# A change to a kernel

A Trainium2 kernel in raw Bass. Each change is traced through the code before it is run; then its result is given, and at the end why.

## The inputs

From the reference program:

~~~python
kernel_name = 'mk_macaron_d1_jaxref_r8_0ead74'
~~~

The reference program's inputs, by name, type and shape:

~~~text
L0_attn_x: float32 [32, 256, 128]
L0_attn_W_in: float32 [772, 128]
L0_attn_conv_w: float32 [512, 4]
L0_attn_conv_b: float32 [512]
L0_attn_dt_bias: float32 [4]
L0_attn_A_log: float32 [4]
L0_attn_Dskip: float32 [4]
L0_attn_norm_w: float32 [256]
L0_attn_W_out: float32 [128, 256]
L0_attn_ln_g: float32 [128]
L0_attn_ln_b: float32 [128]
L0_ffn_Wr: float32 [128, 8]
L0_ffn_br: float32 [8]
L0_ffn_W1: float32 [8, 128, 256]
L0_ffn_b1: float32 [8, 256]
L0_ffn_W2: float32 [8, 256, 128]
L0_ffn_b2: float32 [8, 128]
~~~

## The kernel

This version passes the check below. Parts that the changes do not touch are left out, as marked.

~~~python
from contextlib import ExitStack
from itertools import chain
import concourse.bass as bass
from concourse import mybir
ALU = mybir.AluOpType
ACT = mybir.ActivationFunctionType
AX = mybir.AxisListType
F32 = mybir.dt.float32
BF16 = mybir.dt.bfloat16
I32 = mybir.dt.int32
ENGINE = mybir.EngineType
P = 128
D = 128
D_INNER = 256
NHEADS = 4
HEADDIM = D_INNER // NHEADS
NSTATE = 128
D_CONV = 4
# ... lines 19 to 24 left out
TW = BW * CH
# ... lines 26 to 29 left out
NB = -(-ROWS_BOUND // RING) * RING
GROUPS = NB // GROUP
ROUNDS = NB // RING
ZCOL, XCOL, DTCOL = 0, D_INNER, 2 * D_INNER + 2 * NSTATE
# ... lines 34 to 36 left out
class Chain:
    def __init__(self, eng, sem, base):
        self.eng, self.sem, self.base, self.k = eng, sem, base, 0
    def mark(self, ins):
        ins.then_inc(self.sem, 1)
        self.k += 1
    def settle(self):
        self.eng.wait_ge(self.sem, self.base + self.k)
# ... lines 45 to 48 left out
def advance(side, pieces=1):
    for _ in range(pieces):
        next(side, None)
def alternate(a, b):
    live = [a, b]
    while live:
        for chain_ in list(live):
            if next(chain_, live) is live:
                live.remove(chain_)
            else:
                yield
def finish(side):
    for _ in side:
        pass
RSQRT_STEPS = 12
DISPATCH_STEPS = 2 * TW + 1 + RSQRT_STEPS + 30
MIX0_STEPS = 3 * TW + 2 * RSQRT_STEPS + 17
SCAN_STEPS = 2 * BW + 1 + RSQRT_STEPS
COMBINE_STEPS = TW
def build_program(nc, x, w_in_t, conv_w, conv_b, dt_bias, a_log, dskip, norm_w, w_out_t,
                  ln_g, ln_b, wr, br, w1, b1, w2, b2, out):
    n_seq = x.shape[0]
    NT = n_seq * SEQ // P
    NW = NT // TW
# ... lines 73 to 79 left out
    with ExitStack() as ctx:
# ... lines 81 to 100 left out
        aneg_sb = sb("aneg_sb", [P, NHEADS])
# ... lines 102 to 111 left out
        stats = sb("stats", [P, TW, 6])
        mv = sb("mv", [P, TW, 2])
# ... lines 114 to 130 left out
        xn = sb("xn", [P, 2, TW, D])
# ... lines 132 to 150 left out
        gate = sb("gate", [P, 2, 2, TW])
# ... lines 152 to 157 left out
        yg = sb("yg", [P, 2, TW, D])
# ... lines 159 to 191 left out
        weights_loaded = sem("weights_loaded")
# ... lines 193 to 196 left out
        fixed_act = sem("fixed_act")
        b2_split = sem("b2_split")
        w1_stored = sem("w1_stored")
        b2_ready = sem("b2_ready")
# ... lines 201 to 203 left out
        x_loaded = sem("x_loaded")
# ... lines 205 to 213 left out
        d_plan = per_pass("d_plan")
# ... lines 215 to 226 left out
        c_x = per_pass("c_x")
        out_stored = sem("out_stored")
        m_chain = sem("m_chain")
# ... lines 230 to 241 left out
        m_csr = sem("m_csr")
# ... lines 243 to 264 left out
        WEIGHT_DMAS = 15
        POOL_CONSTS = 10
        def router_ready(eng):
            eng.wait_ge(router_loaded, 16 * 2)
            eng.wait_ge(pool_consts, POOL_CONSTS)
        def consts_ready(eng):
            eng.wait_ge(weights_loaded, 16 * WEIGHT_DMAS)
            eng.wait_ge(pool_consts, POOL_CONSTS)
            eng.wait_ge(fixed_dve, 3)
            eng.wait_ge(fixed_act, 1)
        def step_past(eng, marker):
            eng.sem_inc(marker, 1)
        def expert_of(eng, p, b):
            return nc.values_load(block_expert[0:1, p, b:b + 1], engines=[eng], min_val=0, max_val=NEXP - 1,
                                  skip_runtime_bounds_check_because="the routing's minimum keeps it in 0 to NEXP - 1")
        T_BANKS, H_BANKS, Y_BANKS = ((0,), (0, 1)), (2, 3), ((4,), (4, 5))
        PROJECT_BANKS = (1, 5, 7)
        PROJECT_TILES = [("xBC", i, q) for q in range(2) for i in range(4)] + [("z", m, q) for q in range(2) for m in range(2)]
        def decay_view(s):
# ... lines 284 to 300 stand in the diff
            for k in range(LOOP_TO, NW - 1):
                step(k)
            last_steps()
        block = ctx.enter_context(nc.Block())
        @block.sync
        def _(sp):
            def load_x(v):
                sp.dma_start(X[:, bass.ds(v * TW, TW), :], x_rows[:, bass.ds(v * TW, TW), :]).then_inc(x_loaded, 16)
            load_x(0)
# ... lines 310 to 312 left out
            loads = [
# ... lines 314 to 316 left out
                (dtb_sb[:], dt_bias.partition_broadcast(P)), (aneg_sb[:], a_log.partition_broadcast(P)),
# ... lines 318 to 321 left out
            ]
            assert len(loads) == WEIGHT_DMAS
            for dst, src in loads:
# ... lines 325 to 331 stand in the diff
                    sp.dma_start(rows[:, a:a + k, :], zero[:, 0:k, :]).then_inc(sorted_zeroed[p], 16)
# ... lines 333 to 339 stand in the diff
                sp.dma_start(b2_parts[i:i + 1].rearrange("p e d -> p (e d)"), b2_part[i][:]).then_inc(b2_ready, 16)
            def wait_sp(semaphore, value):
                wait_past(sp, semaphore, value)
# ... lines 343 to 347 left out
            def load(p, g, experts):
                s = g % IN_FLIGHT
                sp.dma_start(xb[:, GROUP * s:GROUP * s + GROUP, :], rows_of(sorted_in[p], g)).then_inc(xb_loaded[p][s], 16)
                for a, e in enumerate(experts):
# ... lines 352 to 356 left out
            def sources_ready(v, p):
                wait_sp(d_plan[p], v + 1)
                wait_sp(scattered[p], 256 * (v + 1))
            def first_loads(v, p):
                sources_ready(v, p)
                for g in range(IN_FLIGHT):
                    load(p, g, experts_of(p, g))
            def store_decays(w):
                wait_sp(cs_loaded, 16 * w)
                wait_sp(m_csr, w + 1)
                sp.dma_start(cs_dram, cs_r[:]).then_inc(cs_stored, 16)
            def spread_decays(w):
                wait_sp(cs_stored, 16 * (w + 1))
                sp.dma_start(csb[:].rearrange("p c k l -> p (c k l)"),
                             cs_dram.rearrange("r l -> (r l)").partition_broadcast(P)).then_inc(cs_loaded, 16)
            def store_out(w, p, combines):
                wait_sp(c_x[p], TW * combines)
                sp.dma_start(out_rows[:, bass.ds(w * TW, TW), :],
                             X[:, bass.ds(w * TW, TW), :]).then_inc(out_stored, 16)
            def experts(v, p, next_v, w=None):
                if w is not None:
                    store_decays(w)
                wait_sp(gathered[p], 256 * v)
                coming = experts_of(p, IN_FLIGHT)
                for g in range(GROUPS):
# ... lines 382 to 386 left out
                    if g == 1 and w is not None:
                        spread_decays(w)
# ... lines 389 to 392 left out
                    elif next_v is not None:
                        load(1 - p, ahead - GROUPS, coming)
                        if ahead + 1 < GROUPS + IN_FLIGHT:
                            coming = experts_of(1 - p, ahead + 1 - GROUPS)
# ... lines 397 to 424 stand in the diff
            pool.memset(wr_pad[:], 0.0).then_inc(pool_fill, 1)
            pool.memset(yg[:], 0.0).then_inc(pool_fill, 1)
            pool.memset(ident[:], 0.0).then_inc(pool_consts, 1)
# ... lines 428 to 451 left out
            def scatter(v, p):
                pool.wait_ge(d_plan[p], v + 1)
                pool.wait_ge(sorted_zeroed[p], 16 * -(-NB // (2 * TW)))
                wait_past(pool, e_T[p], v * NB)
                step_past(pool, pool_past)
                for k in range(2):
                    for i in range(TW):
                        pool.indirect_dma_start(
                            out=sorted_in[p], out_offset=bass.IndirectOffsetOnAxis(ap=idx[:, p, k, i:i + 1], axis=0),
                            in_=xn[:, p, i, :], in_offset=None).then_inc(scattered[p], 16)
            def gather(v, p, other):
# ... lines 463 to 469 stand in the diff
                        pool.indirect_dma_start(
                            out=yg[:, k, i, :], out_offset=None, in_=sorted_out[p],
# ... lines 472 to 492 stand in the diff
                for half in range(2):
                    act.wait_ge(d_T[p], 2 * v + half + 1)
                    act.activation(xnT[:, 512 * half:512 * half + 512], bank[6][:], ACT.Copy).then_inc(d_xT[p], 1)
                    yield
                act.wait_ge(d_margin[p], v + 1)
                act.activation(ex[:], dm[:], ACT.Exp).then_inc(d_exp[p], 1)
                yield
            def prepare(v):
                for half in range(2):
                    act.wait_ge(m_T, 2 * v + half + 1)
                    act.activation(unT[:, 512 * half:512 * half + 512], bank[6][:], ACT.Identity,
                                   bias=lnb_sb[:], scale=lng_sb[:]).then_inc(m_uT, 1)
                    yield
                act.wait_ge(m_abs, v + 1)
                act.activation(dte[:], dta[:], ACT.Exp, scale=-1.0).then_inc(m_exp, 1)
                yield
                act.wait_ge(m_one, v + 1)
                act.activation(dtl[:], dtu[:], ACT.Ln).then_inc(m_log, 1)
                yield
                act.wait_ge(m_csT, v + 1)
                wait_past(act, cs_stored, 16 * v)
                act.activation(cs_r[:], bank[7][0:CH * BW * NHEADS, 0:P], ACT.Copy).then_inc(m_csr, 1)
            def experts(v, p, done, side, at, second=iter(()), second_at=()):
# ... lines 516 to 532 left out
                for b in range(NB):
# ... lines 534 to 536 left out
                    advance(side, at.count(b))
                    advance(second, second_at.count(b))
                finish(second)
                finish(side)
            def project(w):
                def newest(k):
# ... lines 543 to 546 left out
                    act.activation(acc[:, k % 3, :], bank[PROJECT_BANKS[k % 3]][:], ACT.Identity,
                                   bias=conv_b_sb[:, i:i + 1],
                                   scale=conv_w_sb[:, i, D_CONV - 1:D_CONV]).then_inc(p_acc, 1)
# ... lines 550 to 567 left out
            def mixer(w, side):
                def decays(j):
# ... lines 570 to 572 left out
                    first, second = decay_view(decay[:, j % 2, :])
                    for h in range(NHEADS):
                        act.activation(first[:, h, :].rearrange("p (c l) -> p c l", c=CH),
                                       csb[:, :, j * NHEADS + h, :], ACT.Exp,
                                       bias=ncs_t[:, 0, j, h:h + 1]).then_inc(b_decay, 1)
                    for h in range(NHEADS):
                        act.activation(second[:, h, :], csb[:, 1, j * NHEADS + h, :], ACT.Exp,
# ... lines 580 to 587 left out
                advance(side)
                decays(0)
                advance(side)
                wait_past(act, b_x, TW * w)
                for j in range(BW):
                    if j + 1 < BW:
                        decays(j + 1)
                    square(j)
                    if j >= 1:
# ... lines 597 to 638 stand in the diff
                    if half == 1:
                        pe.wait_ge(d_xT[p], 2 * v + 1)
                    pe.wait_ge(d_xn[p], TW * v + 4 * half + 4)
                    for i in range(4):
                        mm = pe.transpose(bank[6][:, P * i:P * i + P], xn[:, p, 4 * half + i, :], ident[:])
# ... lines 644 to 656 left out
            def prepare(v, used):
# ... lines 658 to 685 left out
            def experts(v, p, done, side, at, second=iter(()), second_at=()):
                t_banks, y_banks = T_BANKS[p], Y_BANKS[p]
                pe.wait_ge(d_plan[p], v + 1)
# ... lines 689 to 737 left out
            def project(w, done):
                banks_free(done)
                pe.wait_ge(m_csr, w + 1)
                for n, (what, i, q) in enumerate(PROJECT_TILES):
                    if n >= 3 and PROJECT_TILES[n - 3][0] == "xBC":
                        pe.wait_ge(p_tap, 8 * w + n - 2)
                    elif n >= 3:
                        pe.wait_ge(p_zs, 4 * w + n - 10)
                    first, ready = (XCOL, p_xbc) if what == "xBC" else (ZCOL, p_z)
                    pe.matmul(bank[PROJECT_BANKS[n % 3]][:], w_in_sb[:, first + P * i:first + P * i + P],
                              unT[:, 512 * q:512 * q + 512], start=True, stop=True).then_inc(ready, 1)
                    yield
            def mixer(w, done, side):
# ... lines 751 to 763 left out
                def outputs(j):
                    pe.wait_ge(b_mix, 2 * (BW * w + j + 1))
                    wait_past(pe, b_yz, BW * w + j - 1)
                    first, second = decay_view(decay[:, j % 2, :])
                    for h in range(NHEADS):
                        a = HEADDIM * (h % 2)
                        o = bank[2 + j % 2][a:a + HEADDIM, SEQ * (h // 2):SEQ * (h // 2) + SEQ]
                        pe.matmul(o, xdt[:, j % 2, 0, h, :], first[:, h, :], start=True, stop=False)
# ... lines 772 to 789 left out
                advance(side)
                sources(0)
                advance(side)
                sources(1)
                advance(side)
                outputs(0)
                for j in range(BW):
                    if j + 2 < BW:
                        sources(j + 2)
                    if j + 1 < BW:
                        outputs(j + 1)
                    project_out(j)
# ... lines 802 to 836 stand in the diff
                v, i, h, t, yi = (b[:] for b in bufs)
                y = yi.bitcast(F32)
                yield from ch.link(dve.tensor_scalar(i, v.bitcast(I32), 1, None, ALU.logical_shift_right))
                yield from ch.link(dve.tensor_scalar(yi, i, -1.0, float(MAGIC), ALU.mult, ALU.add))
                yield from ch.link(dve.tensor_scalar(h, v, -0.5, None, ALU.mult))
                for _ in range(3):
                    yield from ch.link(dve.tensor_tensor(t, y, y, ALU.mult))
                    yield from ch.link(dve.tensor_tensor(t, t, h, ALU.mult))
                    yield from ch.link(dve.scalar_tensor_tensor(y, t, 1.5, y, ALU.add, ALU.mult))
            rs = (rs_v, rs_i, rs_h, rs_t, rs_y)
# ... lines 847 to 858 stand in the diff
                for i in range(TW):
                    ch.mark(dve.bn_aggr(mv[:, i, :], stats[:, i, :]))
                    yield
                ch.settle()
                yield from ch.link(dve.tensor_scalar(var_eps[:], mv[:, :, 1], EPS, None, ALU.add))
# ... lines 864 to 880 stand in the diff
                logits = bank[6][:].rearrange("p (i e) -> p i e", i=TW)[:, :, 0:NEXP]
                yield from ch.link(dve.tensor_tensor(lg[:], logits, br_sb[:].unsqueeze(1).broadcast_to([P, TW, NEXP]),
                                                     ALU.add))
                src = lg
                for k in range(2):
                    yield from ch.link(dve.tensor_reduce(mx[:, 2 * k, :], src[:], AX.X, ALU.max))
                    yield from ch.link(dve.tensor_tensor(sc[:], src[:], over_experts(mx[:, 2 * k, :]), ALU.is_equal))
                    yield from ch.link(dve.tensor_tensor(sc[:], sc[:], expert_rev[:], ALU.mult))
# ... lines 889 to 891 left out
                    if k == 0:
                        yield from ch.link(dve.scalar_tensor_tensor(lg2[:], oh[:, 0], -HUGE, lg[:], ALU.mult, ALU.add))
                        src = lg2
                dve.tensor_tensor(chosen[:], oh[:, 0], oh[:, 1], ALU.add).then_inc(d_chosen[p], 1)
                dve.tensor_tensor(dm[:], mx[:, 2, :], mx[:, 0, :], ALU.subtract).then_inc(d_margin[p], 1)
                yield
                def places():
# ... lines 899 to 901 left out
                    yield from ch.link(dve.tensor_tensor_scan(incl[:].rearrange("p e i -> p (e i)"),
                                                              not_first[:].rearrange("p e i -> p (e i)"),
                                                              bank[6][:, 64:128], 0.0, ALU.mult, ALU.add))
                    yield from ch.link(dve.tensor_tensor(rank[:], incl[:], total, ALU.subtract))
                    yield from ch.link(dve.tensor_tensor(rank[:], rank[:], before, ALU.add))
                    yield from ch.link(dve.tensor_tensor(cmp[:], incl[:, :, TW - 1:TW].broadcast_to([P, NEXP, TW]),
                                                         tile_start[:], ALU.is_gt))
                    yield from ch.link(dve.tensor_reduce(nblk[:], cmp[:], AX.X, ALU.add))
                    yield from ch.link(dve.tensor_tensor_scan(bend[:], ones[:, 0:NEXP], nblk[:], 0.0, ALU.mult, ALU.add))
                    yield from ch.link(dve.tensor_tensor(bstart[:], bend[:], nblk[:], ALU.subtract))
                    yield from ch.link(dve.scalar_tensor_tensor(rank[:], bstart[:].unsqueeze(2).broadcast_to([P, NEXP, TW]),
                                                                float(P), rank[:], ALU.mult, ALU.add))
                    by_tile = rank[:].rearrange("p e i -> p i e")
                    for k in range(2):
                        yield from ch.link(dve.tensor_tensor(sc[:], oh[:, k], by_tile, ALU.mult))
                        yield from ch.link(dve.tensor_reduce(pos[:, k, :], sc[:], AX.X, ALU.add))
                    yield from ch.link(dve.tensor_tensor(bcmp[:], bend[0:1, :].unsqueeze(1).broadcast_to([1, NB, NEXP]),
                                                         block_no[:], ALU.is_le))
                    yield from ch.link(dve.tensor_reduce(bsum[:], bcmp[:], AX.X, ALU.add))
                    wait_past(dve, gathered[p], 256 * v)
                    ch.mark(dve.tensor_scalar(block_expert[0:1, p, :], bsum[:], float(NEXP - 1), None, ALU.min))
                    dve.tensor_copy(idx[:, p], pos[:]).then_inc(d_plan[p], 1)
                    yield
                if p == 0:
                    yield from places()
                    yield from other
                else:
                    yield from alternate(other, places())
                dve.wait_ge(d_exp[p], v + 1)
                yield from ch.link(dve.tensor_scalar(rs_t[:], ex[:], 2.0, 2.0, ALU.mult, ALU.add))
                yield from ch.link(dve.reciprocal(gate[:, p, 0, :], rs_t[:]))
                yield from ch.link(dve.tensor_tensor(gate[:, p, 1, :], gate[:, p, 0, :], ex[:], ALU.mult))
                assert ch.k == DISPATCH_STEPS, ch.k
# ... lines 935 to 950 stand in the diff
                assert ch.k == COMBINE_STEPS
            def prepare(v):
                ch = Chain(dve, m_chain, v * MIX0_STEPS)
                step_past(dve, dve_past)
                yield from moments(ch, v, mix_stats, mix_mv, mix_v)
# ... lines 956 to 958 left out
                yield from ch.link(dve.tensor_tensor(mix_t[:], r1[:], r1[:], ALU.mult))
                yield from ch.link(dve.tensor_tensor(mix_v[:], mix_t[:], mix_mv[:, :, 1], ALU.mult))
                yield from ch.link(dve.tensor_scalar(mix_v[:], mix_v[:], EPS, None, ALU.add))
                yield from rsqrt(ch, prep)
                yield from ch.link(dve.tensor_tensor(mix_h[:], r1[:], y, ALU.mult))
                for i in range(TW):
                    dve.tensor_scalar(un[:, i, :], x_tile(v, i), mix_mv[:, i, 0:1], mix_h[:, i:i + 1],
                                      ALU.subtract, ALU.mult).then_inc(m_u, 1)
                    yield
                yield from ch.link(dve.scalar_tensor_tensor(mix_t[:], mix_mv[:, :, 0], -1.0, r1[:], ALU.mult, ALU.mult))
                yield from ch.link(dve.tensor_scalar(mix_v[:], r1[:], 1.0, None, ALU.add))
                dve.wait_ge(m_u, TW * (v + 1))
                for i in range(TW):
                    ch.mark(dve.tensor_scalar(x_tile(v, i), x_tile(v, i), mix_v[:, i:i + 1], mix_t[:, i:i + 1],
                                              ALU.mult, ALU.add))
# ... lines 974 to 976 left out
                for c in range(CH):
                    ch.mark(dve.tensor_tensor(dtx[:, c], raw[:, c], dtb_sb[:].unsqueeze(1).broadcast_to([P, BW, NHEADS]),
                                              ALU.add))
                yield
                ch.settle()
                dve.scalar_tensor_tensor(dta[:], dtx[:], -1.0, dtx[:], ALU.mult, ALU.max).then_inc(m_abs, 1)
                yield
                dve.wait_ge(m_exp, v + 1)
                dve.tensor_scalar(dtu[:], dte[:], 1.0, None, ALU.add).then_inc(m_one, 1)
                yield
                dve.wait_ge(m_one, v + 1)
                ch.mark(dve.reciprocal(dtr[:], dtu[:]))
                yield from ch.link(dve.tensor_scalar(dta[:], dtu[:], -1.0, None, ALU.add))
                yield from ch.link(dve.scalar_tensor_tensor(dta[:], dta[:], -1.0, dte[:], ALU.mult, ALU.add))
                yield from ch.link(dve.tensor_tensor(dta[:], dta[:], dtr[:], ALU.mult))
                dve.wait_ge(m_log, v + 1)
                yield from ch.link(dve.tensor_tensor(dta[:], dta[:], dtl[:], ALU.add))
                yield from ch.link(dve.scalar_tensor_tensor(dt_t[:], dtx[:], 0.0, dta[:], ALU.max, ALU.add))
                dve.tensor_tensor(a_t[:].rearrange("p c j h -> p (c j) h"), dt_t[:].rearrange("p c j h -> p (c j) h"),
                                  aneg_sb[:].unsqueeze(1).broadcast_to([P, CH * BW, NHEADS]), ALU.mult).then_inc(m_a, 1)
# ... lines 997 to 1001 left out
                yield from ch.link(dve.tensor_scalar(ncs_t[:].rearrange("p c j h -> p (c j h)"), sums, -1.0, None,
                                                     ALU.mult))
                step_past(dve, dve_past)
                assert ch.k == MIX0_STEPS, ch.k
            def prepare_weights():
                dve.wait_ge(weights_loaded, 16 * WEIGHT_DMAS)
                dve.wait_ge(fixed_act, 1)
                dve.tensor_scalar(aneg_sb[:], aneg_sb[:], -1.0, None, ALU.mult).then_inc(fixed_dve, 1)
                for m in range(2):
                    dve.tensor_scalar(w_out_sb[:, m, :], w_out_sb[:, m, :], normw_sb[:, m:m + 1], None,
                                      ALU.mult).then_inc(fixed_dve, 1)
                rest = b2_row
                for i in range(3):
                    if i:
                        dve.wait_ge(b2_split, 2 * i - 1)
                        dve.tensor_tensor(b2_rest, rest, b2_part[i - 1][:], ALU.subtract).then_inc(b2_split, 1)
                        dve.wait_ge(b2_split, 2 * i)
                        rest = b2_rest
                    dve.tensor_copy(b2_part[i][:], rest).then_inc(b2_split, 1)
                consts_ready(dve)
            def experts(v, p, done, sides):
                y_banks = Y_BANKS[p]
                def rows(b):
                    dve.wait_ge(e_Y[p], v * NB + b + 1)
                    s = b % RING
                    if b % GROUP == 0 and b >= RING:
                        dve.wait_ge(y_stored[p][s // GROUP], 16 * (ROUNDS * v + b // RING))
                    elif b % GROUP == 0:
                        for q in range(2):
                            wait_past(dve, y_stored[q][s // GROUP], 16 * ROUNDS * done[q])
                    dve.tensor_copy(yb[:, s, :], bank[y_banks[b % len(y_banks)]][:, 0:P]).then_inc(e_y[p], 1)
                for b in range(NB):
                    if b > 0:
                        rows(b)
                    for n in range(max(rate[b] for _, rate in sides)):
                        for side, rate in sides:
                            if n < rate[b]:
                                advance(side)
                    if b == 0:
                        rows(b)
            def convolve(w):
                for q in range(2):
                    for i in range(4):
                        k = 4 * q + i
                        dve.wait_ge(p_acc, 8 * w + k + 1)
                        a = acc[:, k % 3, :].rearrange("p (j t) -> p j t", j=2)
                        v = bank[PROJECT_BANKS[k % 3]][:].rearrange("p (j t) -> p j t", j=2)
                        for back in range(1, D_CONV):
                            if back > 1:
                                dve.wait_ge(p_older, 16 * w + 2 * k + back - 1)
                            ins = dve.scalar_tensor_tensor(
                                a[:, :, back:], v[:, :, :SEQ - back], conv_w_sb[:, i, D_CONV - 1 - back:D_CONV - back],
                                a[:, :, back:], ALU.mult, ALU.add)
                            ins.then_inc(p_older if back < D_CONV - 1 else p_tap, 1)
                            yield
            def mixer(w, side):
                def weights(j):
                    dve.wait_ge(b_T, BW * w + j + 1)
                    wait_past(dve, b_Y, BW * w + j - 1)
                    dve.tensor_tensor(xdt[:, j % 2], bank[0][:].rearrange("p (c h d) -> p c h d", c=CH, h=NHEADS),
                                      dt_t[:, :, j, :].unsqueeze(3).broadcast_to([P, CH, NHEADS, HEADDIM]),
                                      ALU.mult).then_inc(b_xdt, 1)
                    dve.wait_ge(b_G, BW * w + j + 1)
                    dve.tensor_tensor(gm[:, j % 2].rearrange("p a l -> p (a l)"), bank[1][:, 0:3 * P],
                                      causal[:].rearrange("p a l -> p (a l)"), ALU.mult).then_inc(b_gm, 1)
                    advance(side, WEIGHTS_SIDE[j][0])
# ... lines 1068 to 1071 left out
                    for part, cols in ((0, slice(0, SEQ)), (1, slice(SEQ, 3 * P))):
                        n = cols.stop - cols.start
                        dve.scalar_tensor_tensor(mixing[part], mixing[part], 1.0,
                                                 g[:, cols].unsqueeze(1).broadcast_to([P, NHEADS, n]),
                                                 ALU.min, ALU.mult).then_inc(b_mix, 1)
                    advance(side, WEIGHTS_SIDE[j][1])
                def gated(j):
                    dve.wait_ge(b_Y, BW * w + j + 1)
                    wait_past(dve, b_O, BW * w + j - 1)
                    for m in range(2):
                        t = slice(SEQ * j, SEQ * j + SEQ)
                        ch.mark(dve.scalar_tensor_tensor(yz[:, j % 2, m, :], xbc[:, m, t], dskip_sb[:, m:m + 1],
                                                         bank[2 + j % 2][:, SEQ * m:SEQ * m + SEQ], ALU.mult, ALU.add))
                    advance(side, GATED_SIDE[j][0])
                    ch.settle()
                    dve.tensor_tensor(yz[:, j % 2], yz[:, j % 2], zs[:, :, SEQ * j:SEQ * j + SEQ],
                                      ALU.mult).then_inc(b_yz, 1)
                    advance(side, GATED_SIDE[j][1])
# ... lines 1090 to 1097 left out
            def last_norm(w):
                ch = Chain(dve, b_chain, w * SCAN_STEPS + 2 * BW)
                dve.wait_ge(b_o, BW * (w + 1))
                sums = o_sb[:, :, 2 * D:].rearrange("p j (c e) -> p j c e", c=CH)[:, :, :, 0]
                yield from ch.link(dve.tensor_scalar(fin_v[:].rearrange("p (j c) -> p j c", j=BW), sums,
                                                     1.0 / D_INNER, EPS, ALU.mult, ALU.add))
                yield from rsqrt(ch, fin)
                y = fin_y[:].bitcast(F32)
                for i in range(TW):
                    dve.scalar_tensor_tensor(x_tile(w, i), o_sb[:, i // CH, D * (i % CH):D * (i % CH) + D],
                                             y[:, i:i + 1], x_tile(w, i), ALU.mult, ALU.add).then_inc(b_x, 1)
                    yield
# ... lines 1110 to 1140 stand in the diff
            assert sum(map(sum, WEIGHTS_SIDE + GATED_SIDE)) == CHOICE
            ROUTE_RATE = [6, 6, 4, 4, 3, 3, 3, 3, 3, 2, 0, 0, 0, 0, 3, 3, 4, 3, 0] + [6] * (NB - 19)
            TAP_RATE = [0, 0] + [2, 1] * 8 + [0] * (NB - 18)
            NORM_RATE = [0] * 10 + [4, 4, 4, 3, 3, 3, 3, 3, 3, 3, 2, 2] + [0] * (NB - 22)
            assert sum(NORM_RATE) == NORM
# ... lines 1146 to 1171 stand in the diff
    from concourse.bass_utils import run_bass_kernel_spmd
    def col(v, m):
        v = np.asarray(v)
        return np.ascontiguousarray(np.moveaxis(v.reshape(m, P, *v.shape[1:]), 0, 1))
# ... lines 1176 to 1193 left out
~~~

## The check

Each version is built for the chip and then run in the instruction-level simulator with its race detector on. The run must end, and the outputs must be finite and agree with the reference within bounds. A version can fail by a data race, a semaphore race, a deadlock, NaN or inf, wrong values, a read of memory that it has not written, or a refusal by the build. The simulator fills memory that was never written with NaN and refuses most reads of bytes that still belong to an earlier tile. The race detector takes semaphore waits and drains, with what follows from them, as order. Queue order serves between TensorE's matmuls and transposes, except in the row-tile case below; on another engine it does not order a compute instruction's write after an earlier compute instruction's read, whatever the distance. It also counts as data races, when nothing orders them, two engines on one PSUM bank and 32-partition quadrant, reads included; two matmuls from different row tiles of one tiling mode into one bank and quadrant; and two Pool instructions in which different Q7 cores both read or both write the same 16 partitions, the cores being counted from each operand's start partition. A wait on an engine's compute instruction covers its earlier compute instructions. Most reads of SBUF or PSUM bytes last written under another tensor's name are refused, padding included.

## Change 1, to the kernel above

~~~diff
--- before.py
+++ after.py
@@ -284,17 +284,19 @@
             first = s[:, 0:NHEADS * SEQ].rearrange("p (h l) -> p h l", h=NHEADS)
             second = s[:, NHEADS * SEQ:].rearrange("p (h l) -> p h l", h=NHEADS)
             return first, second
-        FIRST, LOOP_FROM, LOOP_TO = -1, 2, NW - 2
-        AGAIN = NW
+        LOOP_FROM, LOOP_TO = 2, NW - 2
         def has(v):
             return not isinstance(v, int) or 0 <= v < NW
-        def count(v):
-            return min(max(v, 0), NW) if isinstance(v, int) else v
+        def served(v, p):
+            if isinstance(v, int):
+                return min(v + 1, NW - 1) if p == 0 else max(v - 1, 0)
+            return v + 1 if p == 0 else v - 1
         def wait_past(eng, semaphore, value):
             if not isinstance(value, int) or value > 0:
                 eng.wait_ge(semaphore, value)
-        def run_steps(eng, step, last_steps):
-            for k in range(FIRST, LOOP_FROM):
+        def run_steps(eng, first_steps, step, last_steps):
+            first_steps()
+            for k in range(1, LOOP_FROM):
                 step(k)
             with eng.Fori(LOOP_FROM, LOOP_TO) as k:
                 step(k)
@@ -325,7 +327,7 @@
                 sp.dma_start(dst, src).then_inc(weights_loaded, 16)
             sp.wait_ge(pool_fill, 2)
             zero = yg[:].rearrange("p k i d -> p (k i) d")
-            for p in range(2):
+            for p in (1, 0):
                 rows = sorted_in[p].rearrange("(k p) d -> p k d", p=P)
                 for a in range(0, NB, 2 * TW):
                     k = min(2 * TW, NB - a)
@@ -333,7 +335,6 @@
             sp.wait_ge(weights_loaded, 16 * WEIGHT_DMAS)
             sp.dma_start(w1_dram.rearrange("e h f -> h e f"), w1_whole).then_inc(w1_stored, 16)
             load_x(1)
-            load_x(2)
             sp.wait_ge(w1_stored, 16)
             sp.wait_ge(b2_split, 5)
             for i in range(3):
@@ -397,28 +398,35 @@
             def step(k):
                 if has(k + 1):
                     if not has(k - 2):
-                        first_loads(k + 1, 0)
-                    experts(k + 1, 0, None, k if has(k) else None)
-                elif has(k):
+                        first_loads(k, 0)
+                        load_x(k + 2)
+                    experts(k, 0, None, k)
+                else:
                     store_decays(k)
                     spread_decays(k)
                 if has(k - 2):
-                    store_out(k - 2, 1, k - 1)
-                if has(k + 3) and not (isinstance(k, int) and k < 0):
+                    store_out(k - 2, 1, k)
+                if has(k + 3):
                     load_x(k + 3)
-                if has(k - 1):
-                    first_loads(k - 1, 1)
-                    experts(k - 1, 1, k + 2 if has(k + 2) else None)
-            for k in range(FIRST, LOOP_FROM):
+                first_loads(k, 1)
+                experts(k, 1, k + 1 if has(k + 2) else None)
+            first_loads(0, 1)
+            experts(0, 1, None)
+            first_loads(0, 0)
+            load_x(2)
+            experts(0, 0, None)
+            store_decays(0)
+            spread_decays(0)
+            for k in range(1, LOOP_FROM):
                 step(k)
             with sp.Fori(LOOP_FROM, LOOP_TO - 1) as k:
                 step(k)
             for k in range(LOOP_TO - 1, NW):
                 step(k)
-            first_loads(AGAIN, 0)
-            experts(AGAIN, 0, None)
-            store_out(NW - 2, 1, NW - 1)
-            store_out(NW - 1, 0, AGAIN + 1)
+            first_loads(NW - 1, 0)
+            experts(NW - 1, 0, None)
+            store_out(NW - 2, 1, NW)
+            store_out(NW - 1, 0, NW)
             sp.wait_ge(out_stored, 16 * NW)
         @block.gpsimd
         def _(pool):
@@ -463,7 +471,7 @@
                 for s in range(IN_FLIGHT):
                     pool.wait_ge(y_stored[p][s], 16 * ROUNDS * (v + 1))
                 wait_past(pool, c_x[p], TW * v)
-                wait_past(pool, c_x[1 - p], TW * count(other))
+                wait_past(pool, c_x[1 - p], TW * other)
                 step_past(pool, pool_past)
                 for k in range(2):
                     for i in range(TW):
@@ -472,21 +480,25 @@
                             in_offset=bass.IndirectOffsetOnAxis(ap=idx[:, p, k, i:i + 1], axis=0)).then_inc(gathered[p], 16)
             def step(k):
                 if has(k - 2):
-                    gather(k - 2, 1, k + 1)
-                if has(k - 1):
-                    scatter(k - 1, 1)
-                if has(k + 1):
-                    gather(k + 1, 0, k - 1)
+                    gather(k - 1, 1, k)
+                scatter(k, 1)
+                gather(k, 0, k)
                 if has(k + 2):
-                    scatter(k + 2, 0)
+                    scatter(k + 1, 0)
+            def first_steps():
+                scatter(0, 1)
+                scatter(0, 0)
+                gather(0, 1, 0)
+                gather(0, 0, 1)
+                scatter(1, 0)
             def last_steps():
-                gather(NW - 3, 1, NW)
-                scatter(NW - 2, 1)
-                scatter(AGAIN, 0)
-                gather(NW - 2, 1, NW)
-                gather(AGAIN, 0, NW - 1)
-            scatter(0, 0)
-            run_steps(pool, step, last_steps)
+                k = NW - 1
+                gather(k - 1, 1, k)
+                scatter(k, 1)
+                scatter(k, 0)
+                gather(k, 1, k)
+                gather(k, 0, NW)
+            run_steps(pool, first_steps, step, last_steps)
         @block.scalar
         def _(act):
             def route(v, p):
@@ -597,42 +609,41 @@
                         take_out(j - 1)
                 take_out(BW - 1)
             def step(k):
-                side = route(k - 1, 1) if has(k - 1) else iter(())
-                projection = project(k) if has(k) else iter(())
-                if has(k + 1):
-                    experts(k + 1, 0, (count(k + 1), count(k - 1)), side, ROUTE_AT, projection, PROJECT_AT)
-                finish(projection)
+                experts(k, 0, (k, k), route(k, 1), ROUTE_AT, project(k), PROJECT_AT)
+                side = route(k + 1, 0) if has(k + 2) else iter(range(3))
+                mixer(k, side)
+                experts(k, 1, (k + 1, k), chain(side, prepare(k + 1)), PREPARE_AT)
+            def first_steps():
+                finish(route(0, 1))
+                act.wait_ge(weights_loaded, 16 * WEIGHT_DMAS)
+                act.activation(aneg_sb[:], aneg_sb[:], ACT.Exp).then_inc(fixed_act, 1)
+                consts_ready(act)
+                experts(0, 1, (0, 0), route(0, 0), (3, 4, 6))
+                experts(0, 0, (0, 1), iter(()), ())
+                finish(prepare(0))
+                finish(project(0))
+                side = route(1, 0)
+                mixer(0, side)
                 finish(side)
-                side = route(k + 2, 0) if has(k + 2) else iter(range(3))
-                if has(k):
-                    mixer(k, side)
-                if has(k + 1):
-                    side = chain(side, prepare(k + 1))
-                if has(k - 1):
-                    experts(k - 1, 1, (count(k + 2), count(k - 1)), side, PREPARE_AT)
-                finish(side)
+                finish(prepare(1))
             ROUTE_AT = (11, 13, 22)
             PROJECT_AT = (1, 3) + tuple(range(5, 23))
             PREPARE_AT = (1, 15, 17, 19, 20, 22)
             def last_steps():
                 k = NW - 1
                 finish(project(k))
-                finish(route(k - 1, 1))
+                finish(route(k, 1))
                 mixer(k, iter(range(3)))
-                experts(k - 1, 1, (NW, k - 1), route(AGAIN, 0), (3, 4, 6))
-                experts(AGAIN, 0, (NW, k), iter(()), ())
-            finish(route(0, 0))
-            act.wait_ge(weights_loaded, 16 * WEIGHT_DMAS)
-            act.activation(aneg_sb[:], aneg_sb[:], ACT.Exp).then_inc(fixed_act, 1)
-            consts_ready(act)
-            run_steps(act, step, last_steps)
+                experts(k, 1, (k, k), route(k, 0), (3, 4, 6))
+                experts(k, 0, (k, NW), iter(()), ())
+            run_steps(act, first_steps, step, last_steps)
         @block.tensor
         def _(pe):
             def small_banks_free(plans0, plans1, prepared):
-                wait_past(pe, d_plan[0], count(plans0))
-                wait_past(pe, d_plan[1], count(plans1))
-                wait_past(pe, m_chain, count(prepared) * MIX0_STEPS)
-                wait_past(pe, m_csr, count(prepared))
+                wait_past(pe, d_plan[0], plans0)
+                wait_past(pe, d_plan[1], plans1)
+                wait_past(pe, m_chain, prepared * MIX0_STEPS)
+                wait_past(pe, m_csr, prepared)
             def route(v, p, used):
                 small_banks_free(*used)
                 for half in range(2):
@@ -802,35 +813,36 @@
                     if j == 1:
                         advance(side)
             def step(k):
-                side = route(k - 1, 1, (k + 2, k - 1, k + 1)) if has(k - 1) else iter(())
-                projection = project(k, (count(k + 1), count(k - 1), count(k))) if has(k) else iter(())
-                if has(k + 1):
-                    experts(k + 1, 0, (count(k + 1), count(k - 1), count(k)), side, ROUTE_AT, projection, PROJECT_AT)
-                finish(projection)
+                experts(k, 0, (k, k, k), route(k, 1, (k + 1, k, k + 1)), ROUTE_AT, project(k, (k, k, k)), PROJECT_AT)
+                side = route(k + 1, 0, (k + 1, k + 1, k + 1)) if has(k + 2) else iter(())
+                mixer(k, (k + 1, k, k), side)
                 finish(side)
-                side = route(k + 2, 0, (k + 2, k, k + 1)) if has(k + 2) else iter(())
-                if has(k):
-                    mixer(k, (count(k + 2), count(k - 1), count(k)), side)
+                routed = k + 2 if has(k + 2) else k + 1
+                experts(k, 1, (k + 1, k, k + 1), prepare(k + 1, (routed, k + 1, k + 1)), PREPARE_AT)
+            def first_steps():
+                router_ready(pe)
+                finish(route(0, 1, (0, 0, 0)))
+                consts_ready(pe)
+                pe.wait_ge(b2_ready, 16 * 3)
+                experts(0, 1, (0, 0, 0), route(0, 0, (0, 1, 0)), (3, 4, 5, 6))
+                experts(0, 0, (0, 1, 0), iter(()), ())
+                finish(prepare(0, (1, 1, 0)))
+                finish(project(0, (1, 1, 0)))
+                side = route(1, 0, (1, 1, 1))
+                mixer(0, (1, 1, 0), side)
                 finish(side)
-                side = prepare(k + 1, (k + 3, k, k + 1)) if has(k + 1) else iter(())
-                if has(k - 1):
-                    experts(k - 1, 1, (count(k + 2), count(k - 1), count(k + 1)), side, PREPARE_AT)
-                finish(side)
+                finish(prepare(1, (2, 1, 1)))
             ROUTE_AT = (10, 12, 14, 19)
             PROJECT_AT = (0, 2, 4, 6, 8, 10, 12, 14, 16, 18, 20, 21)
             PREPARE_AT = (15, 16, 18, 21, 22)
             def last_steps():
                 k = NW - 1
-                finish(project(k, (NW, k - 1, k)))
-                finish(route(k - 1, 1, (NW, k - 1, NW)))
-                mixer(k, (NW, k - 1, k), iter(()))
-                experts(k - 1, 1, (NW, k - 1, NW), route(AGAIN, 0, (NW, k, NW)), (3, 4, 5, 6))
-                experts(AGAIN, 0, (NW, k, NW), iter(()), ())
-            router_ready(pe)
-            finish(route(0, 0, (0, 0, 0)))
-            consts_ready(pe)
-            pe.wait_ge(b2_ready, 16 * 3)
-            run_steps(pe, step, last_steps)
+                finish(project(k, (k, k, k)))
+                finish(route(k, 1, (k, k, NW)))
+                mixer(k, (k, k, k), iter(()))
+                experts(k, 1, (k, k, NW), route(k, 0, (k, NW, NW)), (3, 4, 5, 6))
+                experts(k, 0, (k, NW, NW), iter(()), ())
+            run_steps(pe, first_steps, step, last_steps)
         @block.vector
         def _(dve):
             def rsqrt(ch, bufs):
@@ -847,12 +859,10 @@
             prep = (mix_v, mix_i, mix_h, mix_t, mix_y)
             fin = (fin_v, fin_i, fin_h, fin_t, fin_y)
             def x_tile(w, i):
-                if isinstance(w, int):
-                    w = min(w, NW - 1)
                 return X[:, bass.ds(w * TW + i, 1), :].rearrange("p a d -> p (a d)")
-            def moments(ch, v, stats, mv, var_eps):
+            def moments(ch, w, stats, mv, var_eps):
                 for i in range(TW):
-                    ch.mark(dve.bn_stats(stats[:, i, :], x_tile(v, i)))
+                    ch.mark(dve.bn_stats(stats[:, i, :], x_tile(w, i)))
                     yield
                 ch.settle()
                 step_past(dve, dve_past)
@@ -864,17 +874,18 @@
             def over_experts(a):
                 return a.unsqueeze(2).broadcast_to([P, TW, NEXP])
             def route(v, p, other):
-                if p == 0:
-                    dve.wait_ge(x_loaded, 16 * (count(v + 1)))
+                w = served(v, p)
+                if p == 0 or isinstance(v, int) and v == 0:
+                    dve.wait_ge(x_loaded, 16 * (w + 1))
                     step_past(dve, dve_past)
                 ch = Chain(dve, d_chain[p], v * DISPATCH_STEPS)
                 stats_, mv_, bufs = (mix_stats, mix_mv, prep) if p == 0 else (stats, mv, rs)
-                yield from moments(ch, v, stats_, mv_, bufs[0])
+                yield from moments(ch, w, stats_, mv_, bufs[0])
                 yield from rsqrt(ch, bufs)
                 y = bufs[4][:].bitcast(F32)
                 wait_past(dve, scattered[p], 256 * v)
                 for i in range(TW):
-                    dve.tensor_scalar(xn[:, p, i, :], x_tile(v, i), mv_[:, i, 0:1], y[:, i:i + 1],
+                    dve.tensor_scalar(xn[:, p, i, :], x_tile(w, i), mv_[:, i, 0:1], y[:, i:i + 1],
                                       ALU.subtract, ALU.mult).then_inc(d_xn[p], 1)
                     yield
                 dve.wait_ge(d_logits[p], v + 1)
@@ -935,16 +946,17 @@
                 dve.wait_ge(d_plan[p], v + 1)
                 step_past(dve, dve_past)
             def combine(v, p):
+                w = served(v, p)
                 ch = Chain(dve, c_chain[p], v * COMBINE_STEPS)
                 dve.wait_ge(gathered[p], 256 * (v + 1))
                 for i in range(TW):
-                    ch.mark(dve.scalar_tensor_tensor(x_tile(v, i), yg[:, 0, i, :], gate[:, p, 0, i:i + 1],
-                                                     x_tile(v, i), ALU.mult, ALU.add))
+                    ch.mark(dve.scalar_tensor_tensor(x_tile(w, i), yg[:, 0, i, :], gate[:, p, 0, i:i + 1],
+                                                     x_tile(w, i), ALU.mult, ALU.add))
                     yield
                 ch.settle()
                 for i in range(TW):
-                    dve.scalar_tensor_tensor(x_tile(v, i), yg[:, 1, i, :], gate[:, p, 1, i:i + 1],
-                                             x_tile(v, i), ALU.mult, ALU.add).then_inc(c_x[p], 1)
+                    dve.scalar_tensor_tensor(x_tile(w, i), yg[:, 1, i, :], gate[:, p, 1, i:i + 1],
+                                             x_tile(w, i), ALU.mult, ALU.add).then_inc(c_x[p], 1)
                     yield
                 dve.wait_ge(c_x[p], TW * (v + 1))
                 step_past(dve, dve_past)
@@ -1110,31 +1122,40 @@
                 dve.wait_ge(b_x, TW * (w + 1))
                 step_past(dve, dve_past)
                 assert ch.k == SCAN_STEPS - 2 * BW, ch.k
-            def combined(v, p):
-                return combine(v, p) if has(v) else iter(range(2 * TW))
             def step(k):
-                late = route(k - 1, 1, combined(k - 2, 1)) if has(k - 1) else combined(k - 2, 1)
+                late = route(k, 1, combine(k - 1, 1) if has(k - 2) else iter(range(2 * TW)))
                 if has(k + 2):
-                    early = route(k + 2, 0, combined(k + 1, 0))
+                    early = route(k + 1, 0, combine(k, 0))
                 else:
-                    early = chain(iter(range(NORM + CHOICE + 1)), combined(k + 1, 0), iter(range(3)))
-                taps = convolve(k) if has(k) else iter(())
-                if has(k + 1):
-                    experts(k + 1, 0, (count(k + 1), count(k - 1)),
-                            ((taps, TAP_RATE), (late, ROUTE_RATE), (early, NORM_RATE)))
-                else:
-                    advance(early, NORM)
+                    early = chain(iter(range(NORM + CHOICE + 1)), combine(k, 0), iter(range(3)))
+                taps = convolve(k)
+                experts(k, 0, (k, k), ((taps, TAP_RATE), (late, ROUTE_RATE), (early, NORM_RATE)))
                 finish(taps)
                 finish(late)
-                if has(k):
-                    mixer(k, early)
-                else:
-                    advance(early, CHOICE)
-                norm = chain(iter(range(17)), last_norm(k)) if has(k) else iter(())
-                side = chain(early, alternate(prepare(k + 1), norm) if has(k + 1) else norm)
-                if has(k - 1):
-                    experts(k - 1, 1, (count(k + 2), count(k - 1)), ((side, PREPARE_RATE),))
+                mixer(k, early)
+                norm = chain(iter(range(17)), last_norm(k))
+                side = chain(early, alternate(prepare(k + 1), norm))
+                experts(k, 1, (k + 1, k), ((side, PREPARE_RATE),))
                 finish(side)
+            def first_steps():
+                first = route(0, 1, iter(()))
+                advance(first, NORM)
+                router_ready(dve)
+                finish(first)
+                prepare_weights()
+                side = route(0, 0, iter(()))
+                experts(0, 1, (0, 0), ((side, [20, 17, 0, 0, 7, 6, 17] + [0] * (NB - 7)),))
+                finish(side)
+                side = chain(combine(0, 1), prepare(0))
+                experts(0, 0, (0, 1), ((side, [0] * 12 + [4] * 4 + [8] * (NB - 16)),))
+                finish(side)
+                taps, early = convolve(0), route(1, 0, combine(0, 0))
+                for n in range(8 * (D_CONV - 1)):
+                    advance(taps)
+                    advance(early, 2 if n < NORM - 8 * (D_CONV - 1) else 1)
+                finish(taps)
+                mixer(0, early)
+                finish(chain(early, alternate(prepare(1), chain(iter(range(17)), last_norm(0)))))
             NORM, CHOICE = 2 * TW + 1 + RSQRT_STEPS + TW, 13 + 14
             WEIGHTS_SIDE = ((0, 0), (2, 4), (1, 2), (2, 2))
             GATED_SIDE = ((2, 2), (0, 0), (2, 2), (2, 4))
@@ -1146,26 +1167,21 @@
             PREPARE_RATE = [5] * 4 + [11, 11, 12, 8, 8, 8, 9, 9] + [4] * 6 + [5] * (NB - 18)
             def last_steps():
                 k = NW - 1
-                taps, late = convolve(k), route(k - 1, 1, combine(k - 2, 1))
+                taps, late = convolve(k), route(k, 1, combine(k - 1, 1))
                 for _ in range(8 * (D_CONV - 1)):
                     advance(taps)
                     advance(late)
                 finish(taps)
                 finish(late)
                 mixer(k, iter(()))
-                again = chain(last_norm(k), route(AGAIN, 0, iter(())))
-                experts(k - 1, 1, (NW, k - 1), ((again, [20, 20, 18, 0, 7, 6, 17] + [0] * (NB - 7)),))
-                finish(again)
-                side = combine(k - 1, 1)
-                experts(AGAIN, 0, (NW, k), ((side, [0] * 12 + [2] * TW + [0] * (NB - TW - 12)),))
+                side = chain(last_norm(k), route(k, 0, iter(())))
+                experts(k, 1, (k, k), ((side, [20, 20, 18, 0, 7, 6, 17] + [0] * (NB - 7)),))
                 finish(side)
-                finish(combine(AGAIN, 0))
-            first = route(0, 0, iter(()))
-            advance(first, NORM)
-            router_ready(dve)
-            finish(first)
-            prepare_weights()
-            run_steps(dve, step, last_steps)
+                side = combine(k, 1)
+                experts(k, 0, (k, NW), ((side, [0] * 12 + [2] * TW + [0] * (NB - TW - 12)),))
+                finish(side)
+                finish(combine(k, 0))
+            run_steps(dve, first_steps, step, last_steps)
 def kernel(**inputs):
     import numpy as np
     import concourse.bacc as bacc
~~~

### Trace

1. Hunks in order.
 - Helpers: `FIRST`, `AGAIN` and `count` go; `served(v, p)` maps a visit to a window; `run_steps` takes `first_steps`.
 - SP: zeroing order of `sorted_in`, `load_x(2)` moved, and a new schedule of loads, decays and `store_out`.
 - Pool: the `gather`/`scatter` schedule and the `c_x` counts.
 - ACT and PE: schedules and `done`/`used` tuples, which touch the waits for banks 0 to 7.
 - DVE: `x_tile` clamp removed, `route` and `combine` go through `served`, and the first and last steps are rewritten.

2. Which windows does each pass serve? Visit 0 of p=1 gives `max(-1, 0)` = 0, the first expert layer of window 0. Visits 1 to NW-1 of p=1 give windows 0 to NW-2, the second layer. For p=0, visits 0 to NW-2 give windows 1 to NW-1, first layer, and visit NW-1 gives `min(NW, NW-1)` = NW-1, second layer. Every window gets two layers. A symbolic k reaches NW-3, so `route(k + 1, 0)` uses window k+2 = NW-1 at most. Removing the clamp leaves no index out of range.

3. Is each visit made once per engine?
 - DVE route p=0: 0 and 1 in `first_steps`, 2 to NW-2 from `route(k + 1, 0)` for k = 1 to NW-3, and NW-1 last.
 - DVE route p=1: 0, then 1 to NW-2, then NW-1.
 - Combine p=1: 0; k-1 = 1 to NW-3 in steps 2 to NW-2; then NW-2 and NW-1 last. Step 1 uses `iter(range(2 * TW))`, because `combine(0, 1)` is done.
 - Combine p=0: 0 to NW-1.
 The chain bases `v * DISPATCH_STEPS` and `v * COMBINE_STEPS` stay contiguous.

4. Data order of X. `combine(0, 1)` precedes `prepare(0)` in one chain. `combine(k, 0)` (window k+1) precedes `prepare(k + 1)` through `early`. `last_norm(k-1)` ends in `dve.wait_ge(b_x, ...)` before `route(k, 1)` reads window k-1. `combine` ends with its own `c_x` wait. These close it.

5. Input loads. `route(0, 1)` waits 16, `route(0, 0)` 32, `route(1, 0)` 48, `route(2, 0)` 64. `load_x(2)` follows `first_loads(0, 0)`, whose `d_plan[0] >= 1` comes after the wait for 32. `load_x(3)` follows `first_loads(1, 0)`, after the wait for 48. `load_x(4)` follows SP's `experts(1, 0)`, while DVE's wait for 64 is at block 10 there. The last symbolic load is k = NW-4, window NW-1. Could load 1 help meet the wait for 16? Loads 0 and 1 share `x_loaded`. The Trainium skill's DMA page warns that with two DMAs in flight on one semaphore a wait can pass early. The old text had this pair, and load 2 as well, against the same first wait; the new text separates load 2 and adds no such pair. It remains a small residual risk, not a new one.

6. Who protects `yg`, the zero source, from the first gather? Pool issues `scatter(0, 1)` and `scatter(0, 0)` first, and they wait `sorted_zeroed[1]` and `sorted_zeroed[0]` in full. Only then comes `gather(0, 1, 0)`. Both zero transfers have finished reading.

7. Later uses of `yg`. `gather(0, 0, 1)` waits `c_x[1] >= 8`, set by `combine(0, 1)`. In step k, `gather(k - 1, 1, k)` waits `c_x[0] >= 8k`, set by `combine(k-1, 0)`; `gather(k, 0, k)` waits `c_x[1] >= 8k`, set by `combine(k-1, 1)`. Last: `gather(k, 1, k)` waits 8(NW-1) on p=0 and `gather(k, 0, NW)` waits 8·NW on p=1. All have producers earlier on DVE.

8. Could Pool and DVE block each other? `places` of `route(1, 0)` waits `gathered[0] >= 256`. That gather needs `c_x[1] >= 8` from DVE's `experts(0, 0)`, already past. `scatter(1, 0)` stands after it. In step k, `places` for (k+1, 0) runs in the mixer up to its wait for `gathered[0]`, which comes at the first advance in `experts(k, 1)`; that wait needs `gather(k, 0)`, whose inputs are done after `finish(late)`. At the end `scatter(k, 0)` needs the plan from DVE's `experts(k, 1)`, which does not need `gather(k, 1)`. No cycle.

9. DVE side rates. `NORM` = 16 + 1 + 12 + 8 = 37. In `experts(0, 1)`, 20 + 17 = 37 advances come before the pause; 7, 6, 17 and the ACT and PE positions match the old ending around `route(AGAIN, 0)`. In the convolve loop, 13 trips of 2 and 11 of 1 also make 37, ahead of any logits wait. In `experts(0, 0)`, blocks 12 to 15 give the 16 advances of `combine(0, 1)`. If NB is 24 (the lines that it is computed from are left out; the position lists reach 22), blocks 16 to 22 give 56 advances of `prepare(0)` before `rows(23)`. The yields before its PE-dependent part are 17 + 12 + 4 + 12 + 1 + 8 + 2, plus about 8 for the X updates, or 64. So DVE still serves every row before waiting for PE's `prepare(0)`.

10. PE tuples. `route(k, 1, (k + 1, k, k + 1))`: plans 0 to k of p=0, k of p=1, and prepares 0 to k, all true. `route(k + 1, 0, (k + 1, k + 1, k + 1))` and `prepare(k + 1, (routed, k + 1, k + 1))` with `routed` k+2, or k+1 at k = NW-2, fit. First: (0,0,0), (0,1,0), (1,1,0), (1,1,1), (2,1,1) follow the actual order. Last: (k,k,NW) and (k,NW,NW) fit too. So the bank 6 reuse waits name the latest readers.

11. `done` tuples. Before `experts(k, 0)`: k visits of each pass and k mixers. Before `experts(k, 1)`: k+1, k, k+1. `first_steps` has (0,0,0), (0,1,0), then (1,1,0) for project and mixer; the last steps have (k,k,NW) and (k,NW,NW). ACT and DVE carry the same pairs. The body of `banks_free` is left out, but its counts are exact.

12. Decays. SP stores and spreads row 0 after `experts(0, 0)`; `store_decays(0)` needs `m_csr >= 1` from ACT's `prepare(0)`, which follows ACT's experts. ACT's `prepare(1)` waits `cs_stored >= 16`, which SP gives. `spread_decays(w)` overwrites `csb` only after `m_csr >= w + 1`, issued by ACT after `mixer(w-1)` read it; the Trainium skill's PSUM page calls the ScalarE queue strict FIFO and the check counts a wait as covering earlier instructions. Closed.

13. SP experts. Visit (1, 0) is loaded by `first_loads(1, 0)`, visits 2 to NW-2 by `experts(k, 1, k + 1)`, NW-1 explicitly. `store_out(k - 2, 1, k)` waits 8k, set by `combine(k-1, 1)` on window k-2; the end stores NW-2 and NW-1 at 8·NW. All windows leave once. The step at NW-1 spreads its decays before that wait, so the mixer is fed.

14. Names: no printed line still uses `count`, `AGAIN` or `FIRST`; the unseen lines cannot be checked. `ROUTE_AT` and `NORM` are bound before `run_steps` calls anything.

15. Weighing. No fault follows from the printed lines. The riskiest new access is the first gather into `yg` while it served as the zero source, closed by both `sorted_zeroed` waits in `scatter(0, 1)` and `scatter(0, 0)`. What remains are the left-out bodies and NB. The forecast is a pass.

Verdict before the run: it passes the check (chance of passing: 85 in 100).

### Result

The version passed the check.

## Why change 1 passed

A near version failed with a semaphore race:

~~~text
SemaphoreRace: DVE (I-16525) waits for semaphore $114 x_loaded >= 32, which can be met by SP (I-78) (incremented it to 32) and also by SP (I-79) (incremented it to 48): on hardware the wait may pass after either.
~~~

From that version to this one:

~~~diff
--- before.py
+++ after.py
@@ -336,5 +336,4 @@
             sp.dma_start(w1_dram.rearrange("e h f -> h e f"), w1_whole).then_inc(w1_stored, 16)
             load_x(1)
-            load_x(2)
             sp.wait_ge(w1_stored, 16)
             sp.wait_ge(b2_split, 5)
@@ -401,4 +400,5 @@
                     if not has(k - 2):
                         first_loads(k, 0)
+                        load_x(k + 2)
                     experts(k, 0, None, k)
                 else:
@@ -414,8 +414,8 @@
             experts(0, 1, None)
             first_loads(0, 0)
+            load_x(2)
             experts(0, 0, None)
             store_decays(0)
             spread_decays(0)
-            load_x(3)
             for k in range(1, LOOP_FROM):
                 step(k)
~~~

The easiest place to break was the shared counter `x_loaded`. `route(0, 0)` now runs in DVE's `experts(0, 1)` and waits for 32 (`dve.wait_ge(x_loaded, 16 * (w + 1))`, w = 1). Its first advances precede `rows(0)`, so no `e_Y` wait stands before them.

The near version issued `load_x(2)` directly after `load_x(1)`. The message names SP increments to 32 and to 48, which are those two loads, the second and third on `x_loaded`, as both able to meet that wait.

Here `load_x(2)` follows `first_loads(0, 0)`. Its `sources_ready` waits `d_plan[0]` >= 1, which DVE signals in `route(0, 0)` only after the wait for 32 has passed. In the same way `load_x(3)` follows `first_loads(1, 0)`, behind the wait for 48.

The rule comes from the message, and the Trainium skill's DMA page supports it: two DMAs in flight on one semaphore can pass a wait early. In the old kernel the adjacent pair stood too, but its wait for 32 came at block 10 of `experts(0, 0)`. That is behind `e_Y` waits which follow PE's `b2_ready`; which order the checker counted as its protection is not printed. Between loads 0 and 1 SP waits for `weights_loaded`; no printed line makes SP wait on load 0's own count.

The trace in hindsight. Step 5 decided it: it placed `load_x(2)` behind `d_plan[0]` >= 1 and so behind the wait for 32, the very wait in the near version's message. The recount agrees: 37 for `NORM`, 13 trips of 2 plus 11 of 1, and 56 advances against about 64 yields. Steps 9, 11 and 14 lean on left-out lines (NB, `banks_free`, unseen names), and step 5's close for `load_x(4)` rests on left-out waits in SP's `experts`. The pass settles these for the checker. Step 5's doubt about loads 0 and 1 against the wait for 16 raised no report.

To carry over. When a reschedule moves a consumer's wait earlier, so that no other wait already puts the consumer behind the DMAs in question, check for each DMA on the shared semaphore whose own count is waited for that the next one is issued only after something that follows the wait for that count, or that follows the increments which that wait counts.
